# A change to a kernel

A Trainium2 kernel in Tile for eight cores. Each change is traced through the code before it is run; then its result is given, and at the end why.

## The kernel

This version passes the check below. Parts that the changes do not touch are left out, as marked.

~~~python
from contextlib import ExitStack
from concourse import mybir, bass, masks
F32 = mybir.dt.float32
BF = mybir.dt.bfloat16
U32 = mybir.dt.uint32
ALU = mybir.AluOpType
ACT = mybir.ActivationFunctionType
N = 2304
C = 128
NB = N // 128
E = 8
L1_CHUNKS = [3] * 6
# ... lines 13 to 18 stand in the diff
    res, s = [], 0
    for n in sizes:
        res.append((s, n))
        s += n
    return res
def kernel(tc, ins, outs):
    nc = tc.nc
# ... lines 26 to 40 stand in the diff
            return tl
        x_sb = const.tile([C, N], BF, name="x_sb")
        xv = ins["x"].rearrange("b c h w -> (b c) (h w)")
# ... lines 44 to 48 left out
        blank = const.tile([C, 512], BF, name="blank")
        nc.vector.memset(blank[:], 0.0)
        def keep_warm(n, cols):
            wp = misc([C, 512])
# ... lines 53 to 56 left out
        bq = load("bq", [C, 1], ins["L0_conv_bq"][:].unsqueeze(1))
        wv = load("wv", [C, C], ins["L0_conv_Wv"][:, :])
        gam = load("gam", [C, 1], ins["L0_conv_gamma"][:].unsqueeze(0).to_broadcast([C, 1]))
        bv = load("bv", [C, 1], ins["L0_conv_bv"][:].unsqueeze(1))
        w1 = load("w1", [8, C], ins["L0_conv_se_w1"][:, :])
        w2 = load("w2", [C, 8], ins["L0_conv_se_w2"][:, :])
        rw = load("rw", [C, E], ins["L1_ffn_router_w"][:, :])
        rb = load("rb", [C, E], ins["L1_ffn_router_b"][:].unsqueeze(0).to_broadcast([C, E]))
        we = load("we", [C, E, C], ins["L1_ffn_expert_w"][:, :, :].rearrange("e d c -> d e c"))
# ... lines 66 to 72 stand in the diff
        nc.gpsimd.affine_select(out=g3, in_=g3, pattern=[[-4, 32], [0, 4]], compare_op=ALU.is_ge, fill=0.0,
                                base=0, channel_multiplier=1)
        nc.gpsimd.affine_select(out=g3, in_=g3, pattern=[[4, 32], [0, 4]], compare_op=ALU.is_ge, fill=0.0,
                                base=3, channel_multiplier=-1)
        gmat2 = const.tile([C, C], F32, name="gmat2")
        nc.gpsimd.tensor_scalar(gmat2[:], gmat[:], 1.0 / 1536.0, None, op0=ALU.mult)
# ... lines 79 to 83 left out
        ident = const.tile([C, C], BF, name="ident")
        masks.make_identity(nc, ident[:])
        identf = const.tile([C, C], F32, name="identf")
        nc.gpsimd.tensor_copy(identf[:], ident[:])
        iota8 = const.tile([C, E], U32, name="iota8")
# ... lines 89 to 93 left out
        stats = const.tile([C, 4, 6], F32, name="stats")
# ... lines 95 to 114 left out
        at = const.tile([C, C], BF, name="at")
# ... lines 116 to 118 left out
        ve = const.tile([C, 1], F32, name="ve")
        rstd = const.tile([C, 1], F32, name="rstd")
        xn = const.tile([C, N], BF, name="xn")
        def xn_chunk(k):
            sl = slice(k * 384, (k + 1) * 384)
            nc.vector.tensor_scalar(xn[:, sl], x_sb[:, sl], gst[:, 0:1], rstd[:, 0:1],
                                    op0=ALU.subtract, op1=ALU.mult)
        def fold_weights():
            nc.tensor.matmul(aps[:], lhsT=wq[:], rhs=wk[:], start=True, stop=True)
            nc.scalar.copy(at[:], aps[:])
            abps = misc([C, 1])
            nc.tensor.matmul(abps[:], lhsT=wk[:], rhs=bq[:], start=True, stop=True)
            nc.scalar.copy(ab[:], abps[:])
        def fold_values():
            wvps = misc([C, C], BF)
# ... lines 134 to 154 stand in the diff
        ym = const.tile([C, 1], F32, name="ym")
        h1 = const.tile([8, 1], F32, name="h1")
        yr = const.tile([C, 1], F32, name="yr")
# ... lines 158 to 160 left out
        def se_weights():
            w1ps = misc([C, 8], BF)
            nc.tensor.transpose(w1ps[:], w1[:], ident[0:8, 0:8])
            nc.vector.tensor_copy(w1t[:], w1ps[:])
            w2ps = misc([8, C], BF)
            nc.tensor.transpose(w2ps[:], w2[:], ident[:])
            nc.vector.tensor_copy(w2t[:], w2ps[:])
        def se_means():
            nc.gpsimd.tensor_add(ym[:], asum[:, 0, 0:1], asum[:, 1, 0:1])
            nc.gpsimd.tensor_scalar(ym[:], ym[:], 1.0 / 2304.0, gst[:, 0:1], op0=ALU.mult, op1=ALU.subtract)
# ... lines 171 to 185 stand in the diff
            nc.gpsimd.tensor_scalar(beta[:], yr[:], gst[:, 2:3], gbv[:, 0:1], op0=ALU.mult, op1=ALU.add)
        def xr_scale(k):
            sl = slice(k * 384, (k + 1) * 384)
            nc.gpsimd.tensor_scalar(xr[:, sl], x_sb[:, sl], alpha[:, 0:1], beta[:, 0:1], op0=ALU.mult, op1=ALU.add)
# ... lines 190 to 212 stand in the diff
        sT = const.tile([C, N], BF, name="sT")
        t2 = const.tile([C, NB, C], F32, name="t2")
        every = const.tile([C, 8, N], BF, name="every")
        rlall = const.tile([C, NB], F32, name="rlall")
        varall = const.tile([C, NB], F32, name="varall")
        nc.gpsimd.memset(gTs[:], 0.0)
        ones = const.tile([C, 1], BF, name="ones")
# ... lines 220 to 256 stand in the diff
            nc.sync.dma_start(out=out.rearrange("r c h w -> c r (h w)")[:, :, sl], in_=every[:, :, sl])
        def guard_count():
            ok = const.tile([C, NB], F32, name="ok")
            okb = const.tile([C, NB], BF, name="okb")
# ... lines 261 to 268 stand in the diff
            inc = cc.remote_dma_broadcast_einops(seen[:].unsqueeze(2), mine[:], remote_sem=recv,
                                                 repeat="R p f -> S p R f")
            cc.wait_inc(recv, inc, acquire=[seen[:]])
        def guard_flag():
# ... lines 273 to 275 left out
            nc.vector.tensor_scalar(bad[:], tot[:], 8.0 * N - 0.5, None, op0=ALU.is_lt)
            state["bad"] = bad
        def recompute():
# ... lines 279 to 285 stand in the diff
                neg = small.tile([C, 1], F32, name="neg", tag="neg")
                nc.vector.reduce_max(neg[:], row[:], axis=mybir.AxisListType.X)
                nc.vector.tensor_scalar_mul(neg[:], neg[:], -1.0)
                nc.scalar.activation(prow[:], row[:], ACT.Exp, bias=neg[:, 0:1])
                av = ps_av.tile([C, MAXB, 129], F32, name="av", tag="av")
                for k in range(6):
                    tp = misc([C, 384], BF)
                    for b in range(3):
                        j = k * 3 + b
                        nc.tensor.transpose(tp[:, b * 128:(b + 1) * 128], prow[:, j * 128:(j + 1) * 128], ident[:])
                    pt = ppool.tile([C, 512], BF, name="p", tag="p")
                    nc.vector.tensor_copy(pt[:, 0:384], tp[:])
                    for b in range(3):
                        j = k * 3 + b
                        nc.tensor.matmul(av[:, 0, :], lhsT=pt[:, b * 128:(b + 1) * 128], rhs=vals[:, j, 0:129],
                                         start=(j == 0), stop=(j == NB - 1))
                rl = small.tile([C, MAXB], F32, name="rl", tag="rl")
# ... lines 303 to 309 stand in the diff
                nc.tensor.transpose(tp[:, 0:128], dst, ident[:])
                nc.vector.tensor_copy(dst_t, tp[:, 0:128])
            tb = const.tile([C, 1, C], F32, name="tb")
            sb = const.tile([C, C], BF, name="sb")
            with tc.For_i(0, NB) as ib:
                av, rl = attend(ib, g, xn, v)
                nc.vector.scalar_tensor_tensor(tb[:, 0, :], av[:, 0, 0:128], rl[:, 0:1],
                                               xrt[:, bass.ds(ib, 1), :].rearrange("p a c -> p (a c)"),
                                               op0=ALU.mult, op1=ALU.add)
                nc.vector.tensor_copy(t[:, bass.ds(ib, 1), :], tb[:])
                normed_transpose(tb, sb[:], sT[:, bass.ds(ib * 128, 128)])
                nc.vector.tensor_copy(s[:, bass.ds(ib, 1), 0:128], sb[:].unsqueeze(1))
            with tc.For_i(0, NB) as ib:
                av, rl = attend(ib, sT, sT, s)
                nc.vector.scalar_tensor_tensor(tb[:, 0, :], av[:, 0, 0:128], rl[:, 0:1],
                                               t[:, bass.ds(ib, 1), :].rearrange("p a c -> p (a c)"),
                                               op0=ALU.mult, op1=ALU.add)
# ... lines 327 to 333 stand in the diff
                nc.scalar.copy(gT[0:E, 0:128], gtp[:, 0:128])
                yw = ywpool.tile([C, E, C], BF, name="yw", tag="yw")
# ... lines 336 to 342 stand in the diff
                for e in range(E):
                    nc.tensor.matmul(op[:, 0, :], lhsT=yw[:, e, :], rhs=ident[:], start=False, stop=(e == E - 1))
# ... lines 345 to 415 stand in the diff
            else:
# ... lines 417 to 508 stand in the diff
        def accumulate(i):
            layer, k, b0, nb, js = steps[i]
            if js[0] == 0:
                avs[layer, k] = ps_av.tile([C, MAXB, 129], F32, name="av", tag="av")
            av = avs[layer, k]
            p = ptiles.pop(i)
            vals = v if layer == 1 else s
            for n, j in enumerate(js):
                for b in range(nb):
# ... lines 518 to 529 stand in the diff
            nc.vector.tensor_copy(gst[:], gps[:])
            nc.gpsimd.tensor_tensor(rstd[:], ve[:], mhalf[:, 0:1], op=ALU.pow)
            se_means()
            fold_weights()
            fold_values()
# ... lines 535 to 584 stand in the diff
~~~

## The check

Each version is built for the chip and then run in the instruction-level simulator with its race detector on. The run must end, and the outputs must be finite and agree with the reference within bounds. A version can fail by a data race, a semaphore race, a deadlock, NaN or inf, wrong values, a read of memory that it has not written, or a refusal by the build. The simulator fills memory that was never written with NaN and refuses most reads of bytes that still belong to an earlier tile. Tile gives a tile its slot at its first write; tiles of one tag take their slots in the order in which the code first writes them, while other ready work may be reordered; a deadlock over slots is found when the kernel is built.

## Change 1, to the kernel above

~~~diff
--- before.py
+++ after.py
@@ -13,6 +13,7 @@
 L2_CHUNKS = [3, 3, 3, 2, 2, 2, 2, 1]
 MAXB = 3
 LOOKAHEAD = 2
+POOL_SUMS = 13
 def input_shard_spec():
     return {"x": (("core_a", "core_b", "hbm"), None, None, None)}
 def spans(sizes):
@@ -26,15 +27,17 @@
     out = outs[0]
     with ExitStack() as st:
         const = st.enter_context(tc.sbuf_pool(name="const", bufs=1))
-        small = st.enter_context(tc.sbuf_pool(name="small", bufs=4))
-        work = st.enter_context(tc.sbuf_pool(name="work", bufs=5))
-        ywpool = st.enter_context(tc.sbuf_pool(name="yw", bufs=10))
+        small = st.enter_context(tc.sbuf_pool(name="small", bufs=16))
+        work = st.enter_context(tc.sbuf_pool(name="work", bufs=9))
+        ywpool = st.enter_context(tc.sbuf_pool(name="yw", bufs=NB))
         ppool = st.enter_context(tc.sbuf_pool(name="pp", bufs=8))
-        ps_s = st.enter_context(tc.psum_pool(name="ps_s", bufs=3))
         ps_av = st.enter_context(tc.psum_pool(name="ps_av", bufs=2))
-        ps_m = st.enter_context(tc.psum_pool(name="ps_m", bufs=3))
-        def misc(shape, dt=F32):
-            return ps_m.tile(shape, dt, name="misc", tag="misc")
+        banks = [st.enter_context(tc.psum_pool(name=f"bank{n}", bufs=1)) for n in range(6)]
+        turn = [0]
+        def misc(shape, dt=F32, bank=None):
+            if bank is None:
+                bank = turn[0] = (turn[0] + 1) % len(banks)
+            return banks[bank].tile(shape, dt, name="misc", tag="misc")
         def load(name, shape, src, eng=None, dt=BF):
             tl = const.tile(shape, dt, name=name)
             (eng or nc.sync).dma_start(out=tl[:], in_=src)
@@ -66,7 +69,7 @@
         eb = const.tile([C, C], BF, name="eb")
         nc.gpsimd.memset(eb[:], 0.0)
         nc.sync.dma_start(out=eb[0:E, :], in_=ins["L1_ffn_expert_b"][:, :])
-        gTs = const.tile([C, 5, 384], BF, name="gTs")
+        gTs = const.tile([C, len(L2_CHUNKS), 384], BF, name="gTs")
         gmat = const.tile([C, C], F32, name="gmat")
         nc.gpsimd.memset(gmat[:], 1.0 / 6.0)
         g3 = gmat[:].rearrange("p (q r) -> p q r", r=4)
@@ -134,21 +137,26 @@
             nc.tensor.transpose(wvps[:], wv[:], ident[:])
             nc.vector.tensor_scalar_mul(wvt[:], wvps[:], gam[:, 0:1])
         g = const.tile([C, N], BF, name="g")
-        def g_chunk(k):
+        def g_chunk(k, bank=None):
             sl = slice(k * 384, (k + 1) * 384)
-            gp = misc([C, 384])
+            gp = misc([C, 384], bank=bank)
             nc.tensor.matmul(gp[:], lhsT=at[:], rhs=xn[:, sl], start=True, stop=True)
+            return gp
+        def g_store(k, gp):
+            sl = slice(k * 384, (k + 1) * 384)
             if k == 0:
                 nc.scalar.activation(g[:, sl], gp[:], ACT.Identity, bias=ab[:, 0:1])
             else:
                 nc.vector.tensor_scalar_add(g[:, sl], gp[:], ab[:, 0:1])
-        def v_chunk(k):
-            vp = misc([C, 3, C])
+        def v_chunk(k, bank=None):
+            vp = misc([C, 3, C], bank=bank)
             for b in range(3):
                 j = k * 3 + b
                 nc.tensor.matmul(vp[:, b, :], lhsT=xn[:, j * 128:(j + 1) * 128], rhs=wvt[:], start=True, stop=True)
+            return vp
+        def v_store(k, vp):
             nc.vector.tensor_copy(v[:, k * 3:(k + 1) * 3, 0:128], vp[:])
-        xr = const.tile([C, N], F32, name="xr")
+        xr = const.tile([C, N], BF, name="xr")
         xrt = const.tile([C, NB, C], F32, name="xrt")
         w1t = const.tile([C, 8], F32, name="w1t")
         w2t = const.tile([8, C], F32, name="w2t")
@@ -171,15 +179,20 @@
             nc.gpsimd.tensor_scalar(yr[:], mv[:, 0:1], 2.0 / 3.0, ym[:, 0:1], op0=ALU.mult, op1=ALU.add)
             nc.gpsimd.tensor_mul(ym[:], yr[:], rstd[:])
             nc.gpsimd.tensor_mul(gbv[:], gam[:], bv[:])
-        def se_hidden():
-            h1p = misc([8, 1])
+        ysig = const.tile([C, 1], F32, name="ysig")
+        def se_hidden(bank):
+            h1p = misc([8, 1], bank=bank)
             nc.tensor.matmul(h1p[:], lhsT=w1t[:], rhs=ym[:], start=True, stop=True)
+            return h1p
+        def se_relu(h1p):
             nc.vector.tensor_scalar_max(h1[:], h1p[:], 0.0)
-        def se_gate():
-            h2p = misc([C, 1])
+        def se_gate(bank):
+            h2p = misc([C, 1], bank=bank)
             nc.tensor.matmul(h2p[:], lhsT=w2t[:], rhs=h1[:], start=True, stop=True)
-            ysig = const.tile([C, 1], F32, name="ysig")
+            return h2p
+        def se_tanh(h2p):
             nc.scalar.activation(ysig[:], h2p[:], ACT.Tanh, scale=0.5)
+        def se_affine():
             nc.gpsimd.tensor_scalar(ysig[:], ysig[:], 0.5, 0.5, op0=ALU.mult, op1=ALU.add)
             nc.gpsimd.tensor_mul(yr[:], ysig[:], rstd[:])
             nc.gpsimd.tensor_scalar(alpha[:], yr[:], 1.0, None, op0=ALU.add)
@@ -190,23 +203,26 @@
         def halve_experts():
             nc.gpsimd.tensor_scalar(we[:], we[:], 0.5, None, op0=ALU.mult)
             nc.gpsimd.tensor_scalar(eb[0:E, :], eb[0:E, :], 0.5, None, op0=ALU.mult)
-        def xr_chunk(k):
-            xp = misc([C, 3, C])
+        def xr_chunk(k, bank):
+            xp = misc([C, 3, C], BF, bank=bank)
             for b in range(3):
                 j = k * 3 + b
-                nc.tensor.transpose(xp[:, b, :], xr[:, j * 128:(j + 1) * 128], identf[:])
+                nc.tensor.transpose(xp[:, b, :], xr[:, j * 128:(j + 1) * 128], ident[:])
+            return xp
+        def xr_store(k, xp):
             nc.vector.tensor_copy(xrt[:, k * 3:(k + 1) * 3, :], xp[:])
         def row_stats(src, b0, nb):
             mvb = small.tile([C, MAXB, 2], F32, name="mvb", tag="mvb")
             s6 = small.tile([C, MAXB, 6], F32, name="s6", tag="s6")
-            for b in range(nb):
+            ve_ = small.tile([C, MAXB], F32, name="ve_", tag="ve_")
+            rs = small.tile([C, MAXB], F32, name="rs", tag="rs")
+            def sums(b=0):
                 nc.vector.bn_stats(s6[:, b, :], src[:, b0 + b, :])
-            for b in range(nb):
+            def moments(b=0):
                 nc.vector.bn_aggr(mvb[:, b, :], s6[:, b, :])
-            ve_ = small.tile([C, MAXB], F32, name="ve_", tag="ve_")
-            nc.vector.tensor_scalar_add(ve_[:, 0:nb], mvb[:, 0:nb, 1], 1e-5)
-            rs = small.tile([C, MAXB], F32, name="rs", tag="rs")
-            return mvb, ve_, rs
+            def eps():
+                nc.vector.tensor_scalar_add(ve_[:, 0:nb], mvb[:, 0:nb, 1], 1e-5)
+            return mvb, ve_, rs, [sums, moments, eps]
         def row_rstd(ve_, rs, nb):
             nc.gpsimd.tensor_tensor(rs[:, 0:nb], ve_[:, 0:nb], mhalf[:, 0:nb], op=ALU.pow)
         t = const.tile([C, NB, C], F32, name="t")
@@ -220,37 +236,55 @@
         nc.gpsimd.memset(ones[:], 1.0)
         seen = const.tile([1, 8], F32, name="seen")
         mine = const.tile([1, 1], F32, name="mine")
-        def pick_experts(hT, nb):
-            lp = misc([C, MAXB, E])
-            for b in range(nb):
-                nc.tensor.matmul(lp[:, b, :], lhsT=hT[:, b * 128:(b + 1) * 128], rhs=rw[:], start=True, stop=True)
-            lg = small.tile([C, MAXB, E], F32, name="lg", tag="lg")
-            nc.vector.tensor_add(lg[:, 0:nb], lp[:, 0:nb], rb[:].unsqueeze(1).to_broadcast([C, nb, E]))
-            top = small.tile([C, MAXB, 8], F32, name="top", tag="top")
-            idx = small.tile([C, MAXB, 8], U32, name="idx", tag="idx")
-            for b in range(nb):
-                nc.vector.max(top[:, b, :], lg[:, b, :])
-            dd = small.tile([C, MAXB], F32, name="dd", tag="dd")
-            nc.vector.tensor_sub(dd[:, 0:nb], top[:, 0:nb, 0], top[:, 0:nb, 1])
-            th = small.tile([C, 2 * MAXB], F32, name="th", tag="th")
-            nc.scalar.activation(th[:, 0:nb], dd[:, 0:nb], ACT.Tanh, scale=0.5)
-            nc.scalar.activation(th[:, nb:2 * nb], dd[:, 0:nb], ACT.Tanh, scale=-0.5)
-            for b in range(nb):
-                nc.vector.max_index(idx[:, b, :], top[:, b, :], lg[:, b, :])
-            eq = small.tile([C, 2 * MAXB, E], F32, name="eq", tag="eq")
-            nc.vector.tensor_tensor(eq[:, 0:2 * nb].rearrange("p (r b) e -> p r b e", r=2),
-                                    iota8[:].unsqueeze(1).unsqueeze(1).to_broadcast([C, 2, nb, E]),
-                                    idx[:, 0:nb, 0:2].rearrange("p b r -> p r b").unsqueeze(3).to_broadcast([C, 2, nb, E]),
-                                    op=ALU.is_equal)
-            return th, eq
-        def gate_values(th, eq, gates, nb):
-            eqv = eq[:, 0:2 * nb]
-            nc.vector.scalar_tensor_tensor(eqv, th[:, 0:2 * nb].unsqueeze(2).to_broadcast([C, 2 * nb, E]), 1.0, eqv,
-                                           op0=ALU.add, op1=ALU.mult)
-            g32 = small.tile([C, MAXB, E], F32, name="g32", tag="g32")
-            nc.vector.tensor_add(g32[:, 0:nb], eq[:, 0:nb], eq[:, nb:2 * nb])
-            nc.vector.tensor_copy(gates[:, 0:nb], g32[:, 0:nb])
-            return g32
+        class Router:
+            def __init__(self, hT, gates, nb):
+                self.hT, self.gates, self.nb = hT, gates, nb
+                self.lg = small.tile([C, MAXB, E], F32, name="lg", tag="lg")
+                self.top = small.tile([C, MAXB, 8], F32, name="top", tag="top")
+                self.dd = small.tile([C, MAXB], F32, name="dd", tag="dd")
+                self.th = small.tile([C, 2 * MAXB], F32, name="th", tag="th")
+                self.idx = small.tile([C, MAXB, 8], U32, name="idx", tag="idx")
+                self.eq = small.tile([C, 2 * MAXB, E], F32, name="eq", tag="eq")
+                self.g32 = small.tile([C, MAXB, E], F32, name="g32", tag="g32")
+            def logits(self, bank=None):
+                lp = misc([C, MAXB, E], bank=bank)
+                for b in range(self.nb):
+                    nc.tensor.matmul(lp[:, b, :], lhsT=self.hT[:, b * 128:(b + 1) * 128], rhs=rw[:],
+                                     start=True, stop=True)
+                return lp
+            def add_bias(self, lp):
+                nb = self.nb
+                nc.vector.tensor_add(self.lg[:, 0:nb], lp[:, 0:nb], rb[:].unsqueeze(1).to_broadcast([C, nb, E]))
+            def maxima(self):
+                for b in range(self.nb):
+                    nc.vector.max(self.top[:, b, :], self.lg[:, b, :])
+            def margin(self):
+                nb = self.nb
+                nc.vector.tensor_sub(self.dd[:, 0:nb], self.top[:, 0:nb, 0], self.top[:, 0:nb, 1])
+            def tanhs(self):
+                nb = self.nb
+                nc.scalar.activation(self.th[:, 0:nb], self.dd[:, 0:nb], ACT.Tanh, scale=0.5)
+                nc.scalar.activation(self.th[:, nb:2 * nb], self.dd[:, 0:nb], ACT.Tanh, scale=-0.5)
+            def indices(self):
+                for b in range(self.nb):
+                    nc.vector.max_index(self.idx[:, b, :], self.top[:, b, :], self.lg[:, b, :])
+            def places(self):
+                nb = self.nb
+                nc.vector.tensor_tensor(
+                    self.eq[:, 0:2 * nb].rearrange("p (r b) e -> p r b e", r=2),
+                    iota8[:].unsqueeze(1).unsqueeze(1).to_broadcast([C, 2, nb, E]),
+                    self.idx[:, 0:nb, 0:2].rearrange("p b r -> p r b").unsqueeze(3).to_broadcast([C, 2, nb, E]),
+                    op=ALU.is_equal)
+            def weigh(self):
+                nb = self.nb
+                eqv = self.eq[:, 0:2 * nb]
+                nc.vector.scalar_tensor_tensor(eqv, self.th[:, 0:2 * nb].unsqueeze(2).to_broadcast([C, 2 * nb, E]),
+                                               1.0, eqv, op0=ALU.add, op1=ALU.mult)
+            def combine(self):
+                nb = self.nb
+                nc.vector.tensor_add(self.g32[:, 0:nb], self.eq[:, 0:nb], self.eq[:, nb:2 * nb])
+            def rounded(self):
+                nc.vector.tensor_copy(self.gates[:, 0:self.nb], self.g32[:, 0:self.nb])
         def gather_to_out(cc, recv, part, sl):
             inc = cc.remote_dma_broadcast_einops(every[:, :, sl], part, remote_sem=recv, repeat="R p f -> S p R f")
             cc.wait_inc(recv, inc, acquire=[every[:, :, sl]])
@@ -261,8 +295,12 @@
             nc.vector.tensor_scalar(ok[:], rlall[:], 1e-25, None, op0=ALU.is_ge)
             nc.vector.scalar_tensor_tensor(ok[:], rlall[:], 1e25, ok[:], op0=ALU.is_le, op1=ALU.mult)
             nc.vector.scalar_tensor_tensor(okb[:], varall[:], 2e-5, ok[:], op0=ALU.is_ge, op1=ALU.mult)
-            fl = misc([1, NB])
-            nc.tensor.matmul(fl[:], lhsT=ones[:], rhs=okb[:], start=True, stop=True)
+            state["okb"] = okb
+        def guard_sum(bank):
+            fl = misc([1, NB], bank=bank)
+            nc.tensor.matmul(fl[:], lhsT=ones[:], rhs=state["okb"][:], start=True, stop=True)
+            return fl
+        def guard_mine(fl):
             nc.vector.reduce_sum(mine[:], fl[:], axis=mybir.AxisListType.X)
         def guard_share():
             recv = cc.sems[len(L2_CHUNKS)]
@@ -279,7 +317,7 @@
             def attend(ib, queries, keys, vals):
                 row, prow = xr, x_sb
                 for k in range(6):
-                    sp = ps_s.tile([C, 512], F32, name="sp", tag="sp")
+                    sp = misc([C, 512])
                     nc.tensor.matmul(sp[:, 0:384], lhsT=queries[:, bass.ds(ib * 128, 128)], rhs=keys[:, k * 384:(k + 1) * 384],
                                      start=True, stop=True)
                     nc.vector.tensor_copy(row[:, k * 384:(k + 1) * 384], sp[:, 0:384])
@@ -303,7 +341,9 @@
                 nc.vector.reciprocal(rl[:, 0:1], av[:, 0, 128:129])
                 return av, rl
             def normed_transpose(src, dst, dst_t):
-                mvb, ve_, rs = row_stats(src, 0, 1)
+                mvb, ve_, rs, parts = row_stats(src, 0, 1)
+                for part in parts:
+                    part()
                 row_rstd(ve_, rs, 1)
                 nc.vector.tensor_scalar(dst, src[:, 0, :], mvb[:, 0, 0:1], rs[:, 0:1], op0=ALU.subtract, op1=ALU.mult)
                 tp = misc([C, 384], BF)
@@ -327,7 +367,10 @@
                 hT = work.tile([C, 384], BF, name="hT", tag="hT")
                 normed_transpose(tb, sb[:], hT[:, 0:128])
                 gates = small.tile([C, MAXB, E], BF, name="gates", tag="gates")
-                g32 = gate_values(*pick_experts(hT, 1), gates, 1)
+                rt = Router(hT, gates, 1)
+                rt.add_bias(rt.logits())
+                for part in (rt.maxima, rt.margin, rt.tanhs, rt.indices, rt.places, rt.weigh, rt.combine, rt.rounded):
+                    part()
                 gtp = misc([E, 384], BF)
                 nc.tensor.transpose(gtp[:, 0:128], gates[:, 0, :], ident[:])
                 gT = gTs[:, 0, :]
@@ -336,7 +379,7 @@
                 zb = work.tile([C, MAXB, C], BF, name="z", tag="z")
                 nc.vector.tensor_copy(zb[:, 0, :], tb[:, 0, :])
                 for q in range(2):
-                    gated(yw, hT, g32, 0, q, False)
+                    weigh_experts(yw, experts(hT, 0, q), rt.g32, 0, q, "dve")
                 op = misc([C, MAXB, C])
                 nc.tensor.matmul(op[:, 0, :], lhsT=eb[:], rhs=gT[:, 0:128], start=True, stop=False)
                 nc.tensor.matmul(op[:, 0, :], lhsT=zb[:, 0, :], rhs=ident[:], start=False, stop=False)
@@ -345,71 +388,90 @@
                 nc.scalar.copy(g[:, bass.ds(ib * 128, 128)], op[:, 0, :])
             with tc.collective(replica_groups=[list(range(8))], shared_outs=[every[:]], sems=1) as cc2:
                 gather_to_out(cc2, cc2.sems[0], g[:], slice(0, N))
-        now = {"pe": 0, "dve": 0, "pool": 0, "act": 0}
-        items = []
-        drained = []
         state = {}
-        class item:
-            def __init__(self, f, after=(), base=0, pe=0, dve=0, pool=0, act=0):
-                self.f, self.after, self.base, self.out = f, after, base, None
-                self.cost = {"pe": pe, "dve": dve, "pool": pool, "act": act}
-                items.append(self)
-            def ready(self):
-                if any(dep.out is None for dep, _ in self.after):
-                    return float("inf")
-                at = max([self.base] + [dep.out + d for dep, d in self.after])
-                return max(at, now["dve"] - 500) if self.cost["pe"] and self.cost["dve"] else at
-            def emit(self):
-                items.remove(self)
-                at = self.ready()
-                for eng in ("pe", "dve", "pool", "act"):
-                    if self.cost[eng]:
-                        at = now[eng] = max(now[eng], at + (0 if eng == "pe" else 150)) + self.cost[eng]
-                self.out = at
-                self.f()
-        def fill(room):
-            while room > 0:
-                able = [(it.ready(), n, it) for n, it in enumerate(items)]
-                if not able or min(able)[0] > now["pe"]:
-                    return
-                it = min(able)[2]
-                it.emit()
-                room -= it.cost["pe"]
-        def normalise(k, b0, nb, av, rl, resid, res, dst, extra):
-            st = {}
-            def stats():
-                nc.vector.reciprocal(rl, av[:, 0:nb, 128])
-                for b in range(nb):
-                    nc.vector.scalar_tensor_tensor(res[:, b0 + b, :], av[:, b, 0:128], rl[:, b:b + 1],
-                                                   resid[:, b0 + b, :], op0=ALU.mult, op1=ALU.add)
-                st["mvb"], st["ve"], st["rs"] = row_stats(res, b0, nb)
+        ops = []
+        free = {"pe": 0, "dve": 200, "act": 0, "pool": 600}
+        bank_free = [0] * len(banks)
+        def hop(a, b):
+            if a == b:
+                return {"pe": 0, "dve": 130, "act": 170, "pool": 110}[a]
+            return 200 if a == "pe" else 165
+        class op:
+            def __init__(self, f, deps=(), base=0, bank=False, bulk=False, frees=None, step=None, lag=0, **cost):
+                self.f, self.base, self.bank, self.bulk, self.frees, self.step = f, base, bank, bulk, frees, step
+                self.deps = [d if isinstance(d, tuple) else (d, None) for d in deps] + ([(frees, None)] if frees else [])
+                self.cost, self.lag, self.out, self.slot, self.tail, self.value = cost, lag, None, None, 0, None
+                self.waiting = len(self.deps)
+                self.users = []
+                for d, _ in self.deps:
+                    d.users.append(self)
+                ops.append(self)
+            def ready(self, eng):
+                at = self.base
+                for d, lat in self.deps:
+                    at = max(at, d.out + (hop(d.eng, eng) if lat is None else lat))
+                if self.bank:
+                    at = max(at, min(f for f in bank_free if f is not None))
+                return at
+            def emit(self, eng, start):
+                if self.bank:
+                    slot = min((f, n) for n, f in enumerate(bank_free) if f is not None)[1]
+                    bank_free[slot] = None
+                    self.slot = slot
+                    self.value = self.f(slot)
+                elif self.frees:
+                    self.value = self.f(self.frees.value, eng)
+                else:
+                    self.value = self.f()
+                free[eng] = start + self.cost[eng]
+                self.eng, self.out = eng, free[eng] + self.lag
+                if self.frees:
+                    bank_free[self.frees.slot] = self.out + 165
+                for u in self.users:
+                    u.waiting -= 1
+        def normalise(last, b0, nb, av, rl, resid, res, dst, extra, before):
+            mvb, ve_, rs, (sums, moments, eps) = row_stats(res, b0, nb)
+            def recip():
+                nc.vector.reciprocal(rl, av()[:, 0:nb, 128])
+            def add(b):
+                nc.vector.scalar_tensor_tensor(res[:, b0 + b, :], av()[:, b, 0:128], rl[:, b:b + 1],
+                                               resid[:, b0 + b, :], op0=ALU.mult, op1=ALU.add)
             def power():
-                row_rstd(st["ve"], st["rs"], nb)
-                extra(st["mvb"])
-            def scale():
-                for b in range(nb):
-                    nc.vector.tensor_scalar(dst[:, b, 0:128], res[:, b0 + b, :], st["mvb"][:, b, 0:1],
-                                            st["rs"][:, b:b + 1], op0=ALU.subtract, op1=ALU.mult)
-            it = item(stats, base=now["pe"], dve=700 + 540 * nb)
-            it.emit()
-            it = item(power, [(it, -400)], pool=(505, 664, 824)[nb - 1])
-            return item(scale, [(it, -150)], dve=256 * nb)
-        def post1(k, b0, nb, av):
+                row_rstd(ve_, rs, nb)
+                extra(mvb)
+            def scale(b):
+                nc.vector.tensor_scalar(dst[:, b, 0:128], res[:, b0 + b, :], mvb[:, b, 0:1], rs[:, b:b + 1],
+                                        op0=ALU.subtract, op1=ALU.mult)
+            r = op(recip, [last], dve=75)
+            adds = [op((lambda b: lambda: add(b))(b), [r] + before, dve=263) for b in range(nb)]
+            agg = []
+            for b in range(nb):
+                q = op((lambda b: lambda: sums(b))(b), [adds[b]], dve=202)
+                agg.append(op((lambda b: lambda: moments(b))(b), [q], dve=75))
+            e = op(eps, agg, dve=70)
+            p = op(power, [e], pool=(505, 664, 824)[nb - 1])
+            return adds, [op((lambda b: lambda: scale(b))(b), [p], dve=256) for b in range(nb)]
+        def post1(last, k, b0, nb, av):
             def extra(mvb):
                 nc.gpsimd.tensor_copy(varall[:, b0:b0 + nb], mvb[:, 0:nb, 1])
-            def transposes():
-                tp = misc([C, 384], BF)
+            def transposes(bank):
+                tp = misc([C, 384], BF, bank=bank)
                 for b in range(nb):
                     nc.tensor.transpose(tp[:, b * 128:(b + 1) * 128], s[:, b0 + b, 0:128], ident[:])
+                return tp
+            def store(tp, eng):
                 nc.vector.tensor_copy(sT[:, b0 * 128:(b0 + nb) * 128], tp[:, 0:nb * 128])
-            it = normalise(k, b0, nb, av, rlall[:, b0:b0 + nb], xrt, t, s[:, b0:b0 + nb, :], extra)
-            item(transposes, [(it, 150 if b0 + nb < NB else -200)], pe=200, dve=265)
-        def gated(yw, hT, g32, b, q, on_act):
-            spare = drained and b % 2 == 0
-            yp = ps_s.tile([C, 4, C], F32, name="sp", tag="sp") if spare else misc([C, 4, C])
+            adds, sc = normalise(last, b0, nb, av, rlall[:, b0:b0 + nb], xrt, t, s[:, b0:b0 + nb, :], extra, [xrs[k]])
+            tr = op(transposes, sc, bank=True, pe=66 * nb)
+            sTs.append(op(store, frees=tr, dve=65 + 67 * nb))
+            return adds
+        def experts(hT, b, q, bank=None):
+            yp = misc([C, 4, C], bank=bank)
             nc.tensor.matmul(yp[:].rearrange("p e c -> p (e c)"), lhsT=hT[:, b * 128:(b + 1) * 128],
                              rhs=we[:, q * 4:(q + 1) * 4, :].rearrange("p e c -> p (e c)"), start=True, stop=True)
-            if on_act:
+            return yp
+        def weigh_experts(yw, yp, g32, b, q, eng):
+            if eng == "act":
                 for e in range(4):
                     nc.scalar.activation(yw[:, q * 4 + e, :], yp[:, e, :], ACT.Copy,
                                          scale=g32[:, b, q * 4 + e:q * 4 + e + 1])
@@ -417,92 +479,113 @@
                 nc.vector.tensor_tensor(yw[:, q * 4:(q + 1) * 4, :], yp[:],
                                         g32[:, b, q * 4:(q + 1) * 4].unsqueeze(2).to_broadcast([C, 4, C]),
                                         op=ALU.mult)
-        def post2(k, b0, nb, av):
+        def post2(last, k, b0, nb, av):
             W = nb * 128
-            tail = len(L2_CHUNKS) - 1 - k
-            on_pe = (nb - 1,) if tail >= 3 else (0, 1, 2)
             rl = small.tile([C, MAXB], F32, name="rl", tag="rl")
             hn = work.tile([C, MAXB, C], BF, name="hn", tag="hn")
             hT = work.tile([C, 384], BF, name="hT", tag="hT")
             gates = small.tile([C, MAXB, E], BF, name="gates", tag="gates")
-            gT = gTs[:, k % 5, :]
+            gT = gTs[:, k, :]
             oT = work.tile([C, 384], BF, name="oT", tag="oT")
             z = work.tile([C, MAXB, C], BF, name="z", tag="z")
             yws = [ywpool.tile([C, E, C], BF, name="yw", tag="yw") for _ in range(nb)]
-            st = {}
-            def copy_z(mvb):
-                for b in range(nb):
-                    if b in on_pe:
-                        nc.gpsimd.tensor_copy(z[:, b, :], t2[:, b0 + b, :])
-            def transposes():
-                hp = misc([C, 384], BF)
+            rt = Router(hT, gates, nb)
+            cp = 50 + 107 * nb
+            def transposes(bank):
+                hp = misc([C, 384], BF, bank=bank)
                 for b in range(nb):
                     nc.tensor.transpose(hp[:, b * 128:(b + 1) * 128], hn[:, b, :], ident[:])
+                return hp
+            def store_h(hp, eng):
                 nc.scalar.copy(hT[:, 0:W], hp[:, 0:W])
-            def router():
-                st["th"], st["eq"] = pick_experts(hT, nb)
-            def gate():
-                st["g32"] = gate_values(st["th"], st["eq"], gates, nb)
-            def gate_t():
-                gtp = misc([E, 384], BF)
+            def gate_t(bank):
+                gtp = misc([E, 384], BF, bank=bank)
                 for b in range(nb):
                     nc.tensor.transpose(gtp[:, b * 128:(b + 1) * 128], gates[:, b, :], ident[:])
+                return gtp
+            def store_g(gtp, eng):
                 nc.scalar.copy(gT[0:E, 0:W], gtp[:, 0:W])
-            def add_halves(b):
+            def halves(b):
                 yw = yws[b]
-                return lambda: nc.gpsimd.tensor_add(yw[:, 0:4], yw[:, 0:4], yw[:, 4:8])
-            def add_rest(b):
-                def f():
-                    yw = yws[b]
-                    nc.gpsimd.tensor_add(yw[:, 0:2], yw[:, 0:2], yw[:, 2:4])
-                    nc.gpsimd.tensor_add(yw[:, 0], yw[:, 0], yw[:, 1])
-                    nc.gpsimd.tensor_add(z[:, b, :], yw[:, 0], t2[:, b0 + b, :])
-                return f
-            def finish():
-                op = misc([C, MAXB, C])
-                mms = [(op[:, 0:nb, :].rearrange("p b c -> p (b c)"), eb[:], gT[:, 0:W])]
-                for b in range(nb):
-                    mms.append((op[:, b, :], z[:, b, :], ident[:]))
-                    if b in on_pe:
-                        mms += [(op[:, b, :], yws[b][:, e, :], ident[:]) for e in range(E)]
-                for n, (o, lhsT, rhs) in enumerate(mms):
-                    nc.tensor.matmul(o, lhsT=lhsT, rhs=rhs, start=(n == 0), stop=(n == len(mms) - 1))
-                nc.scalar.copy(oT[:, 0:W], op[:, 0:nb, :].rearrange("p b c -> p (b c)"))
+                nc.gpsimd.tensor_add(yw[:, 0:4], yw[:, 0:4], yw[:, 4:8])
+            def rest(b):
+                yw = yws[b]
+                nc.gpsimd.tensor_add(yw[:, 0:2], yw[:, 0:2], yw[:, 2:4])
+                nc.gpsimd.tensor_add(yw[:, 0], yw[:, 0], yw[:, 1])
+                nc.gpsimd.tensor_add(z[:, b, :], yw[:, 0], t2[:, b0 + b, :])
+            def copy_z(b):
+                nc.gpsimd.tensor_copy(z[:, b, :], t2[:, b0 + b, :])
+            def bias(bank):
+                o = misc([C, MAXB, C], bank=bank)
+                nc.tensor.matmul(o[:, 0:nb, :].rearrange("p b c -> p (b c)"), lhsT=eb[:], rhs=gT[:, 0:W],
+                                 start=True, stop=False)
+                return o
+            def total_(b):
+                o = first.value
+                mms = [z[:, b, :]]
+                if b0 + b >= POOL_SUMS:
+                    mms += [yws[b][:, e, :] for e in range(E)]
+                for n, lhsT in enumerate(mms):
+                    nc.tensor.matmul(o[:, b, :], lhsT=lhsT, rhs=ident[:], start=False,
+                                     stop=(b == nb - 1 and n == len(mms) - 1))
+            def store_o(o, eng):
+                nc.scalar.copy(oT[:, 0:W], o[:, 0:nb, :].rearrange("p b c -> p (b c)"))
             def send():
                 gather_to_out(cc, cc.sems[k], oT[:, 0:W], slice(b0 * 128, (b0 + nb) * 128))
-            it = normalise(k, b0, nb, av, rl[:, 0:nb], t, t2, hn, copy_z)
-            it = item(transposes, [(it, 150)], pe=66 * nb)
-            it = item(router, [(it, 800)], pe=20 * nb, dve=500 + 154 * nb)
-            it = item(gate, [(it, 150)], dve=600)
-            gt = item(gate_t, [(it, 150)], pe=66 * nb)
-            after = [(gt, 700)]
+            adds, sc = normalise(last, b0, nb, av, rl[:, 0:nb], t, t2, hn, lambda mvb: None, [])
+            tr = op(transposes, sc, bank=True, pe=66 * nb)
+            sh = op(store_h, frees=tr, act=cp)
+            lo = op(rt.logits, [sh], bank=True, pe=25 * nb)
+            ab_ = op(lambda lp, eng: rt.add_bias(lp), frees=lo, dve=85)
+            mx = op(rt.maxima, [ab_], dve=77 * nb)
+            mg = op(rt.margin, [mx], dve=71)
+            th = op(rt.tanhs, [mg], act=190)
+            ix = op(rt.indices, [mx], dve=77 * nb)
+            pl = op(rt.places, [ix], dve=102)
+            wg = op(rt.weigh, [pl, th], dve=102)
+            co = op(rt.combine, [wg], dve=85)
+            rd = op(rt.rounded, [co], dve=77)
+            gt = op(gate_t, [rd], bank=True, pe=66 * nb)
+            sg = op(store_g, frees=gt, act=cp)
+            done = []
             for b in range(nb):
+                evs = []
                 for q in range(2):
-                    on_act = tail <= 1 and q == 1
-                    y = item((lambda b, q, a: lambda: gated(yws[b], hT, st["g32"], b, q, a))(b, q, on_act),
-                             [(it, -300)], pe=262, dve=(0 if on_act else 610), act=(1010 if on_act else 0))
-                    after.append((y, 150))
-                if b not in on_pe:
-                    y = item(add_halves(b), [(y, 0)], pool=1150)
-                    after.append((item(add_rest(b), [(y, -100)], pool=1600), 100))
-            it = item(finish, after, pe=66 * nb * 2 + 528 * len([b for b in range(nb) if b in on_pe]))
-            item(send, [(it, 600)], pool=50)
+                    y = op((lambda b, q: lambda bank: experts(hT, b, q, bank))(b, q), [sh, (pl, 50)], bank=True,
+                           bulk=True, pe=263)
+                    evs.append(op((lambda b, q: lambda yp, eng: weigh_experts(yws[b], yp, rt.g32, b, q, eng))(b, q),
+                                  [co], frees=y, dve=602, act=1004))
+                if b0 + b < POOL_SUMS:
+                    h = op((lambda b: lambda: halves(b))(b), evs, pool=1105)
+                    done.append([op((lambda b: lambda: rest(b))(b), [h], pool=1605)])
+                else:
+                    done.append(evs + [op((lambda b: lambda: copy_z(b))(b), [adds[b]], pool=230)])
+            first = it = op(bias, [sg] + [(d, -100) for d in done[0]], bank=True, pe=66 * nb)
+            for b in range(nb):
+                it = op((lambda b: lambda: total_(b))(b), [it] + done[b], pe=66 if b0 + b < POOL_SUMS else 594)
+            so = op(store_o, [it], frees=first, act=cp)
+            op(send, [(so, 0)], pool=50)
+            return adds
         steps = []
         for layer, chunks in ((1, L1_CHUNKS), (2, L2_CHUNKS)):
             for k, (b0, nb) in enumerate(spans(chunks)):
                 per = (3, 2, 1)[nb - 1]
                 steps += [(layer, k, b0, nb, range(j, j + per)) for j in range(0, NB, per)]
+        total = len(steps)
         ptiles = {}
         avs = {}
-        def scores(i):
+        def scores(i, bank):
             layer, k, b0, nb, js = steps[i]
             W = nb * 128
             keys, queries = (xn, g) if layer == 1 else (sT, sT)
-            sp = ps_s.tile([C, 512], F32, name="sp", tag="sp")
+            sp = misc([C, 512], bank=bank)
             for n, j in enumerate(js):
                 nc.tensor.matmul(sp[:, n * W:(n + 1) * W], lhsT=keys[:, j * 128:(j + 1) * 128],
                                  rhs=queries[:, b0 * 128:b0 * 128 + W], start=True, stop=True)
-            W *= len(js)
+            return sp
+        def exps(i, sp):
+            layer, k, b0, nb, js = steps[i]
+            W = nb * 128 * len(js)
             p = ppool.tile([C, 512], BF, name="p", tag="p")
             nc.scalar.activation(p[:, 0:W], sp[:, 0:W], ACT.Exp, bias=(0.0 if layer == 1 else -128.0))
             ptiles[i] = p
@@ -518,12 +601,97 @@
                     q = n * nb + b
                     nc.tensor.matmul(av[:, b, :], lhsT=p[:, q * 128:(q + 1) * 128], rhs=vals[:, j, 0:129],
                                      start=(j == 0 and b == 0), stop=(j == NB - 1 and b == nb - 1))
-        def step_cost(i):
-            return 132 * steps[i][3] * len(steps[i][4])
-        total = len(steps)
+        sTs = []
+        def per_chunk(f, *args):
+            return lambda *more: f(*args, *more)
+        xns = [None] * 2 + [op(per_chunk(xn_chunk, k), dve=290) for k in range(2, 6)]
+        vs = [None]
+        for k in range(1, 6):
+            pv = op(per_chunk(v_chunk, k), [xns[k]] if xns[k] else [], base=250 + 1100 * (k - 1), bank=True, pe=200)
+            vs.append(op((lambda k: lambda vp, eng: v_store(k, vp))(k), frees=pv, dve=465))
+        o1 = op(se_hidden, base=900, bank=True, pe=25)
+        o1 = op(lambda h1p, eng: se_relu(h1p), frees=o1, dve=70)
+        o1 = op(se_gate, [o1], bank=True, pe=25)
+        o1 = op(lambda h2p, eng: se_tanh(h2p), frees=o1, act=200)
+        o1 = op(se_affine, [o1], pool=700)
+        xrs = []
+        gs = [None]
+        for k in range(6):
+            o1 = op(per_chunk(xr_scale, k), [o1], pool=640)
+            px = op(per_chunk(xr_chunk, k), [o1], base=5000 + 1500 * k, bank=True, pe=200)
+            xrs.append(op((lambda k: lambda xp, eng: xr_store(k, xp))(k), frees=px, dve=265))
+        for k in range(1, 6):
+            pg = op(per_chunk(g_chunk, k), [xns[k]] if xns[k] else [], base=5500 + 7200 * (k - 1), bank=True, pe=200)
+            gs.append(op((lambda k: lambda gp, eng: g_store(k, gp))(k), frees=pg, dve=525))
+        op(halve_experts, base=18000, pool=1800)
+        prev_s = prev_av = None
+        chunk_adds = []
+        for i in range(total):
+            layer, k, b0, nb, js = steps[i]
+            cost = 66 * nb * len(js)
+            if layer == 1:
+                need_s = [gs[k], xns[js[0] // 3]]
+                need_av = [vs[js[0] // 3]]
+            else:
+                need_s = [sTs[j // 3] for j in sorted({*js, *range(b0, b0 + nb)})]
+                need_av = []
+            if js[0] == 0 and len(chunk_adds) >= 2:
+                need_av += chunk_adds[-2]
+            prev_s = op(per_chunk(scores, i), [d for d in need_s + [prev_s] if d], bank=True, step=("s", i), pe=cost)
+            ex = op((lambda i: lambda sp, eng: exps(i, sp))(i), frees=prev_s, act=51 + 0.833 * 128 * nb * len(js))
+            prev_av = op(per_chunk(accumulate, i), [d for d in need_av + [prev_av, ex] if d], step=("av", i), pe=cost)
+            if js[-1] == NB - 1:
+                chunk_adds.append((post1 if layer == 1 else post2)(prev_av, k, b0, nb, per_chunk(avs.get, (layer, k))))
+                if (layer, k) == (1, len(L1_CHUNKS) - 1):
+                    gc = op(guard_count, chunk_adds[-1], base=0, dve=260)
+                    gc = op(guard_sum, [sTs[-1], gc], bank=True, pe=25)
+                    gc = op(lambda fl, eng: guard_mine(fl), frees=gc, dve=70)
+                    gc = op(guard_share, [gc], pool=50, lag=8000)
+                    op(guard_flag, [gc], dve=200)
+        for o in reversed(ops):
+            o.tail = min(o.cost.values()) + max([0] + [u.tail + 160 for u in o.users])
+        pending = list(ops)
+        done_av = [0]
+        def rank(o, eng, r):
+            if eng == "pe":
+                if o.step and o.step[0] == "s":
+                    return (0 if o.step[1] - done_av[0] < LOOKAHEAD else 3, 0)
+                return (2, 0) if o.step else (1, -o.tail)
+            if eng == "act":
+                return (0, r)
+            return (0, -o.tail)
+        def choose():
+            best = None
+            held = sum(f is None for f in bank_free)
+            able = {e: [] for e in free}
+            for o in pending:
+                if o.waiting:
+                    continue
+                if o.bank and held >= len(banks) - (1 if o.bulk else 0):
+                    continue
+                if o.step and o.step[0] == "s" and o.step[1] - done_av[0] > LOOKAHEAD:
+                    continue
+                for eng in o.cost:
+                    if eng == "act" and len(o.cost) > 1 and done_av[0] < total - 2:
+                        continue
+                    r = o.ready(eng)
+                    able[eng].append((max(r, free[eng]), r, o))
+            for eng, lst in able.items():
+                if not lst:
+                    continue
+                least = min(x[0] for x in lst)
+                _, at, _, o = min((rank(o, eng, r), at, n, o) for n, (at, r, o) in enumerate(lst) if at <= least + 40)
+                alt = [max(o.ready(e), free[e]) + c for e, c in o.cost.items() if e != eng and
+                       not (e == "act" and done_av[0] < total - 2)]
+                if alt and min(alt) < at + o.cost[eng]:
+                    continue
+                if best is None or at < best[0]:
+                    best = (at, eng, o)
+            return best
         with (tc.collective(replica_groups=[list(range(8))], shared_outs=[every[:], seen[:]],
                             sems=len(L2_CHUNKS) + 1) as cc,
-              tc.manual_schedule(engines={mybir.EngineType.PE, mybir.EngineType.DVE, mybir.EngineType.Pool})):
+              tc.manual_schedule(engines={mybir.EngineType.PE, mybir.EngineType.DVE, mybir.EngineType.Pool,
+                                          mybir.EngineType.Activation})):
             keep_warm(12, 512)
             group_stats()
             nc.vector.tensor_scalar(ve[:], gps[:, 0:1], gps[:, 2:3], gps[:, 1:2], op0=ALU.mult, op1=ALU.add)
@@ -535,50 +703,23 @@
             se_weights()
             keep_warm(12, 128)
             xn_chunk(0)
-            g_chunk(0)
-            v_chunk(0)
+            g_store(0, g_chunk(0))
+            v_store(0, v_chunk(0))
             keep_warm(6, 128)
             xn_chunk(1)
-            scores(0)
-            scores(1)
-            xn_chunk(2)
-            for k in range(3, 6):
-                item((lambda k: lambda: xn_chunk(k))(k), base=100 + 800 * (k - 3), dve=290)
-            for n, k in enumerate(range(1, 6)):
-                item((lambda k: lambda: v_chunk(k))(k), base=250 + 1100 * n, pe=200, dve=465)
-            se = item(se_hidden, base=900, pe=20, dve=70)
-            se = item(se_gate, [(se, 150)], pe=20, pool=900)
-            for k in range(6):
-                se = item((lambda k: lambda: xr_scale(k))(k), [(se, -100)], pool=640)
-                item((lambda k: lambda: xr_chunk(k))(k), [(se, 100)], base=5000 + 1000 * k, pe=400, dve=465)
-            for k in range(1, 6):
-                item((lambda k: lambda: g_chunk(k))(k), base=6200 + 7000 * (k - 1), pe=200, dve=525)
-            item(halve_experts, base=18000, pool=1800)
-            for i in range(total):
-                if i + LOOKAHEAD < total:
-                    scores(i + LOOKAHEAD)
-                layer, k, b0, nb, js = steps[i]
-                fill(330)
-                accumulate(i)
-                now["pe"] += step_cost(i)
-                now["act"] = max(now["act"], now["pe"] - 800)
-                if js[-1] == NB - 1:
-                    av = avs.pop((layer, k))
-                    if layer == 1:
-                        post1(k, b0, nb, av)
-                        if k == len(L1_CHUNKS) - 1:
-                            gc = item(guard_count, base=now["pe"] + 5600, pe=20, dve=400)
-                            gs = item(guard_share, [(gc, 300)], pool=50)
-                            item(guard_flag, [(gs, 8000)], dve=200)
-                    else:
-                        post2(k, b0, nb, av)
-            drained.append(True)
-            wp = ps_s.tile([C, 512], F32, name="sp", tag="sp")
-            while items:
-                it = min((it.ready(), n, it) for n, it in enumerate(items))[2]
-                while it.cost["pe"] and now["pe"] + 66 < it.ready():
-                    nc.tensor.matmul(wp[:, 0:128], lhsT=blank[:, 0:128], rhs=blank[:, 0:128], start=True, stop=True)
-                    now["pe"] += 66
-                it.emit()
+            wp = None
+            while pending:
+                start, eng, o = choose()
+                if eng == "pe" and done_av[0] == total and start > free["pe"] + 400:
+                    spare = [n for n, f in enumerate(bank_free) if f is not None and f <= free["pe"]]
+                    if spare:
+                        wp = misc([C, 512], bank=spare[0])
+                        for _ in range(int((start - free["pe"] - 200) // 66)):
+                            nc.tensor.matmul(wp[:, 0:128], lhsT=blank[:, 0:128], rhs=blank[:, 0:128], start=True,
+                                             stop=True)
+                pending.remove(o)
+                o.emit(eng, start)
+                if o.step and o.step[0] == "av":
+                    done_av[0] += 1
         with tc.If(nc.values_load(state["bad"][:], min_val=0, max_val=1) != 0, preferred_fallthrough_block=False):
             recompute()
~~~

### Trace

1. Hunks in order.
 - Pools: `POOL_SUMS`; `small` 16, `work` 9, `yw` 18 slots; `ps_s`/`ps_m` become six one-buffer `bank{n}` pools, and `ps_av` stays at 2.
 - `gTs` grows to 8 slots.
 - `g_chunk`, `v_chunk`, `se_*` and `xr_chunk` are split into a PE part and a store part; `xr` becomes BF.
 - `row_stats` returns `sums, moments, eps`.
 - `Router` replaces `pick_experts`/`gate_values`.
 - The guard splits into `guard_count`, `guard_sum`, `guard_mine`.
 - `recompute` uses `misc` and `Router`.
 - `item`/`fill` become `op`/`choose` with bank bookkeeping; post1/post2, scores and exps follow.
 - The op graph, tails, ranks and a main loop are added; Activation joins `manual_schedule`.

2. PSUM total. An `av` tile is 3·129·4 = 1548 B, one bank; two of these plus six banks make 8 of 8. `misc([C,512])` F32 is 2048 B, exactly one bank. It fits. Whether lines 95 to 118 allocate `gps` and `aps` through `misc` is not printed.

3. SBUF total.
 - Five BF rows (x_sb, xn, g, xr, sT): 23040. v and s: about 9400.
 - xrt, t, t2: 27648. `every`: 36864. `we`: 2048. gTs: 8·768 = 6144.
 - yw: 18·2048 = 36864. pp: 8192. work: 4 tags·9·768 = 27648. small: about 960·16 = 15360.
 - Other constants are near 10300.
 The sum is about 203500 B against roughly 208 KiB. The margin is about 9 KB.

4. Can pool slots deadlock? `mvb` is used by 6 + 8 chunks, 14 of 16 slots; `hT` by 8 of 9; `yw` by 18 of 18. No slot is reused within the manual schedule. For `av`, chunk m's first `accumulate` takes `need_av += chunk_adds[-2]`, the adds of chunk m−2, which shares its buffer. Those adds depend on `recip`, so both readers of the old tile are emitted first.

5. Can a bank be rewritten too early or stay held forever? `bank_free[slot] = None` holds it from the PE op until the op with `frees` emits, so every reader is traced before the next tile of that bank. Scores wait only for `exps`, experts only for `co` (DVE/ACT work), transposes only for their store. Only `bias` holds a bank across other bank ops, through `total_`. Experts are `bulk` and need fewer than five banks held; five biases at once, all lacking later experts, would be needed for a stall. A full run of the list cannot be done by hand, but nothing printed points there.

6. Accumulation in `bias`/`total_`: `start=True` on `o[:, 0:nb, :]` clears the bank's bits and sets those of all W columns, and later matmuls use `start=False`. The Trainium skill (PSUM) states that a matmul without `first_mm` adds where the bit is set. No other tile uses that bank until `store_o`, so the sum is right even with matmuls to other banks between.

7. `xr_chunk`: `xr` BF, `ident` BF, PSUM tile BF [C,3,C], blocks 256 B apart. The output dtype equals the input's, as a transpose requires on trn2. `xr_store` widens to F32. The rounding is comparable to `x_sb`, already BF. In `recompute`, `row` is now BF too, which matters only if the branch is taken.

8. Since Tile orders accesses by the code's order, every reader must be emitted after its writer.
 - post1 adds read `xrt`: `before=[xrs[k]]`.
 - Layer-2 scores read `sT`: `sTs[j // 3]` for keys and queries.
 - Layer-2 `accumulate` reads `s`: its scores needed `sTs`, which needed `scale`.
 - `xr_scale` reads alpha and beta: after `se_affine`.
 - `guard_count` reads `rlall[:]` and, in `okb`, `varall[:]`, all 18 columns. Is it behind the last writer of `varall`?

9. The writer is post1's `extra`: `nc.gpsimd.tensor_copy(varall[:, b0:b0 + nb], mvb[:, 0:nb, 1])`, called inside `power`. For k = 5 this is columns 15 to 17. The chain is recip → adds → sums → moments → eps → power. The guard is `op(guard_count, chunk_adds[-1], base=0, dve=260)`, and `chunk_adds[-1]` is the list of `adds` alone. Nothing places it after `power`; `sTs[-1]` is a dependency of `guard_sum` only. The old code used `base=now["pe"] + 5600`.

10. Which comes first in the schedule? Take chunk 5's `recip` ending at 0 on DVE.
 - adds: 130–393, 393–656, 656–919. `guard_count` is ready at 919 + 130 = 1049.
 - sums: 919–1121, 1121–1323, 1323–1525; they outrank the guard by tail, since the whole of layer 2 hangs on them.
 - moments: 1525–1600, 1600–1675, 1675–1750.
 - `eps` is ready at 1750 + 130 = 1880. The guard can start at 1750. `choose` keeps ops with `at <= least + 40`, i.e. 1790, so `eps` is outside and the guard is taken.
 Should other DVE work fill that gap, `eps` ends and `power` starts 165 later on Pool, so the guard still has an earlier start unless DVE is busy throughout. Layer-2 steps already running put no work on DVE before their chunk ends.

11. Are columns 15 to 17 written earlier by anything? `varall = const.tile([C, NB], F32, name="varall")` is followed by memsets of `gTs` and `ones` only; post1 is its only printed writer. The tile has its bytes from chunk 0's write, but these 12 B per partition were never written when the guard reads them. Tile then sees the Pool copy as a later write and orders it after the read.

12. Remaining: `gTs` slot k < 8 is zeroed by the memset; `p` tiles outstanding stay under 8 with lookahead 2; the warm-up `wp` takes only unheld banks. These hold.

13. Weighing: the guard's read precedes the last write of `varall` in the emitted order, in a deterministic schedule. The forecast is a read of unwritten memory. The NaN filler would next make `is_ge` fail and push toward `recompute`, but the read itself comes first.

Verdict before the run: it reads memory that it has not written, or goes out of bounds (chance of passing: 8 in 100).

### Result

The version read memory that it had not written, or went out of bounds.

~~~text
concourse.bass_interp.WorkerFailure: Worker process crashed during simulation: 1 (exit code 1), 2 (exit code 1), 3 (exit code 1), 4 (exit code 1), 5 (exit code 1), 6 (exit code 1), 7 (exit code 1), 8 (exit code 1)
Worker 1 raised RuntimeError: Attempt to read data for sbuf tensor varall_235 (id: 59) accessed memory that's partially uninitialized
(The other workers' errors are in this exception's `raised`, and on stderr.)
~~~

## Trying a fix

Steps 9 to 11 found it: `varall_235` is the `varall` tile that `guard_count` reads whole, and its partly uninitialized bytes are columns 15 to 17, which `power` writes later. The repair must put `guard_count` behind every chunk's `power`; each entry of `sTs` stands behind its own.

~~~diff
--- before.py
+++ after.py
@@ -644,5 +644,5 @@
                 chunk_adds.append((post1 if layer == 1 else post2)(prev_av, k, b0, nb, per_chunk(avs.get, (layer, k))))
                 if (layer, k) == (1, len(L1_CHUNKS) - 1):
-                    gc = op(guard_count, chunk_adds[-1], base=0, dve=260)
+                    gc = op(guard_count, sTs, base=0, dve=260)
                     gc = op(guard_sum, [sTs[-1], gc], bank=True, pe=25)
                     gc = op(lambda fl, eng: guard_mine(fl), frees=gc, dve=70)
~~~

All six layer-1 stores must now be emitted before the guard. Each follows `transposes`, `scale` and `power`, so all 18 columns of `varall` and `rlall` are written. No cycle arises, since no `sTs` entry depends on the guard, and no tile or bank is added. What remains is a hidden fault in layer 2 or a value outside the bounds. `halve_experts` also lacks an explicit edge, but its base of 18000 lies well before layer 2. Chance of passing: 87 in 100.

The patched version passed the check.

The run confirms that the message is gone and that no second fault shows in the check; it was not run on a chip. The patch cures the fault. It waits a little further than `power`, through `scale`, transposes and stores, and so gives up an overlap of `guard_count` with the transposes, while `guard_sum` already waited for `sTs[-1]`. "its base of 18000 lies well before layer 2" names only an earliest start; an edge from `halve_experts` to the layer-2 experts and `bias` would fix that order.

## Why change 1 failed

The rule, from the code and the message: every byte of a tile that a DVE instruction reads, as in `guard_count`, needs a writer emitted earlier, since Tile orders accesses as emitted. Before the change only the estimate `base=now["pe"] + 5600` held the guard back. A chip would be harmed (not run): by the code's order the guard would judge leftover bytes, and could trigger or miss `recompute`.

The trace in hindsight. The forecast before the run was right. Steps 8 to 11 decide it: `adds` do not cover `power`, and the costs recount to 1750 against 1880. Step 4 needs a correction: "No slot is reused within the manual schedule" holds for the `mvb`, `hT` and `yw` tags named there, but 204 `p` tiles (108 in layer 1, 96 in layer 2) pass through 8 slots and 14 `av` tiles through 2; the same step then treats the `av` reuse. Step 3 partly rests on left-out lines, since the shapes of `v` and other constants are not printed. Step 5 stopped short of a full run of the list. The patched version passed with the space and bank code unchanged, which settles those doubts for the check.

To carry over. When a change replaces a time estimate by explicit dependencies in a hand-written scheduler, list for each operation every buffer it reads and check that its dependencies, or another order that cannot shift, put it behind the last writer of each byte it reads, including writers tucked into a callback or on another engine.
